# A change to a kernel

A Trainium2 kernel in raw Bass. Each change is traced through the code before it is run; then its result is given, and at the end why.

## The inputs

From the reference program:

~~~python
kernel_name = 'mk_decoder_preln_d4_seqx_r8_8ab293'
~~~

The reference program's inputs, by name, type and shape:

~~~text
x: float32 [2, 512, 128]
ctx_768: float32 [2, 32, 96]
L0_attn_Wq: float32 [128, 128]
L0_attn_Wk: float32 [128, 128]
L0_attn_Wv: float32 [128, 128]
L0_attn_Wo: float32 [128, 128]
L0_attn_q_scale: float32 [16]
L0_attn_k_scale: float32 [16]
L0_xattn_Wq: float32 [128, 128]
L0_xattn_bq: float32 [128]
L0_xattn_Wk: float32 [96, 128]
L0_xattn_bk: float32 [128]
L0_xattn_Wv: float32 [96, 128]
L0_xattn_bv: float32 [128]
L0_xattn_Wo: float32 [128, 128]
L0_xattn_bo: float32 [128]
L0_ffn_W_router: float32 [128, 4]
L0_ffn_W1: float32 [4, 128, 512]
L0_ffn_b1: float32 [4, 512]
L0_ffn_Wo: float32 [512, 128]
L0_ffn_bo: float32 [128]
L0_ffn_ln_gamma: float32 [128]
L0_ffn_ln_beta: float32 [128]
L1_attn_Wq: float32 [128, 128]
L1_attn_bq: float32 [128]
L1_attn_Wk: float32 [128, 128]
L1_attn_bk: float32 [128]
L1_attn_Wv: float32 [128, 128]
L1_attn_bv: float32 [128]
L1_attn_Wo: float32 [128, 128]
L1_attn_norm_w: float32 [8]
L1_xattn_Wq: float32 [128, 512]
L1_xattn_Wk: float32 [96, 512]
L1_xattn_Wv: float32 [96, 512]
L1_xattn_Wo: float32 [512, 128]
L1_xattn_bo: float32 [128]
L1_ffn_router_w: float32 [128, 9]
L1_ffn_router_b: float32 [9]
L1_ffn_w1: float32 [8, 128, 512]
L1_ffn_w2: float32 [8, 512, 128]
L2_attn_mask: bool [256, 256]
L2_attn_Wq: float32 [128, 128]
L2_attn_Wk: float32 [128, 128]
L2_attn_Wv: float32 [128, 128]
L2_attn_Wout: float32 [128, 128]
L2_xattn_Wq: float32 [128, 128]
L2_xattn_Wk: float32 [128, 96]
L2_xattn_Wv: float32 [128, 96]
L2_xattn_Wo: float32 [128, 128]
L2_xattn_bo: float32 [128]
L2_ffn_w_gate: float32 [512, 128]
L2_ffn_w_up: float32 [512, 128]
L2_ffn_w_down: float32 [128, 512]
L3_attn_qw: float32 [128, 128]
L3_attn_kw: float32 [128, 128]
L3_attn_vw: float32 [128, 128]
L3_attn_ow: float32 [128, 128]
L3_xattn_Wq: float32 [128, 128]
L3_xattn_bq: float32 [128]
L3_xattn_Wk: float32 [96, 128]
L3_xattn_bk: float32 [128]
L3_xattn_Wv: float32 [96, 128]
L3_xattn_bv: float32 [128]
L3_xattn_Wo: float32 [128, 128]
L3_xattn_bo: float32 [128]
L3_ffn_router_w: float32 [16, 128]
L3_ffn_router_bias: float32 [16]
L3_ffn_bank_mag: float32 [16, 128, 256]
L3_ffn_bank_freq: float32 [16, 128, 256]
L3_ffn_bank_phase: float32 [16, 256]
L3_ffn_bank_down: float32 [16, 256, 128]
L3_ffn_norm_w: float32 [128]
~~~

## The kernel

This version passes the check below. Parts that the changes do not touch are left out, as marked.

~~~python
import concourse.bass as bass
from concourse import mybir
from contextlib import ExitStack
F32 = mybir.dt.float32
BF16 = mybir.dt.bfloat16
ACT = mybir.ActivationFunctionType
ALU = mybir.AluOpType
AXIS = mybir.AxisListType
P = 128
BATCH, SEQ, D = 2, 512, 128
TILES = BATCH * SEQ // P
TPB = SEQ // P
# ... lines 13 to 15 left out
GH = 4
# ... lines 17 to 23 left out
KEYS, CTX_D = 32, 96
# ... lines 25 to 31 left out
class Signal:
    def __init__(self, handle):
        self.handle, self.base = handle, 0
    def at(self, n):
        return n + self.base
    def close(self, total):
        self.base += total
class Chain:
    def __init__(self, engine, signal):
        self.engine, self.paced, self.count = engine, signal, 0
# ... lines 42 to 62 left out
        self.psum = ctx.enter_context(nc.psum_tensor("psum", [P, 8, BANK], F32))
        self.bank = [self.psum[:, i, :] for i in range(8)]
# ... lines 65 to 109 left out
def norm_scalar(core, act):
    xnT_ps, xnT = core.sig("ln_xnT_ps"), core.sig("ln_xnT")
    for half in range(BATCH):
        act.wait_ge(xnT_ps.handle, xnT_ps.at(half + 1))
        act.copy(core.xnT[:, half * SEQ:(half + 1) * SEQ], core.bank[half][:, :]).then_inc(xnT.handle, 1)
def norm_close(core):
    for name, total in (("ln_stats", TILES), ("ln_aggr", TILES), ("ln_var_eps", BATCH), ("ln_rstd", BATCH),
                        ("ln_xn", TILES), ("ln_xnT_ps", BATCH), ("ln_xnT", BATCH)):
        core.sig(name).close(total)
# ... lines 119 to 123 left out
def attention(core, cfg, w, w_sem, qk, v, attn):
# ... lines 125 to 135 left out
    exp_done, masked, pv_done = sig("weights_exp"), sig("sa_masked"), sig("sa_pv")
# ... lines 137 to 142 left out
    S = 12 if cfg.causal else 16
# ... lines 144 to 156 left out
    E = GH
    stacks = nc.dram_tensor(f"{cfg.name}_stacks", (GROUPS // 2, 2, PARTS, 2, P // 4, SEQ), BF16).ap()
    PLACES = (((0, 3, 1), (3, 2, 1), (5, 1, 1)), ((1, 3, 2), (2, 2, 2), (0, 1, 1)))
    with ExitStack() as ctx:
# ... lines 161 to 165 left out
        split = sbuf("split", [P, 2, 3, SEQ], BF16)
# ... lines 167 to 179 left out
        probs = [sbuf(f"probs{i}", [P, GH, SEQ]) for i in range(3)]
# ... lines 181 to 197 left out
        def ring_order():
# ... lines 199 to 203 left out
            for g in range(GROUPS):
                for u in range(1, U + 1):
                    order += [("scores", *step) for step in steps_at(g, u)]
# ... lines 207 to 248 left out
        def store_part(sp, p, n):
            for kq in range(2):
                first, count, step = PLACES[1 - kq][n]
                rows = split[kq * STACK:(kq + 1) * STACK, p % 2, n:n + 1, :].to_broadcast([STACK, count, SEQ])
                places = stacks[p, kq, first:first + (count - 1) * step + 1:step, :, :, :]
# ... lines 254 to 268 left out
        def squares_of(b):
            return probs[1 + b][:, :, :].rearrange("p h s -> p (h s)")[:, 0:TPB * 2 * P]
# ... lines 271 to 280 left out
        def sum_squares(engine, link, b, done):
# ... lines 282 to 284 left out
            total = factor[:, few_of(b)].rearrange("p (x e) -> p x e", e=E)
# ... lines 286 to 290 left out
            link(engine.tensor_tensor(total, squares[:, :, 0, :], squares[:, :, 1, :], ALU.add))
# ... lines 292 to 322 left out
        def cosines_of_first():
            return probs[0][:, :, :].rearrange("p h s -> p (h s)")[:, 0:TPB * 2 * P]
# ... lines 325 to 370 left out
        def stack_parts(engine, link, src, to, left, high, mid, low, done):
# ... lines 372 to 376 left out
            link(engine.tensor_copy(first, src))
            engine.tensor_copy(places(high), thrice(high)).then_inc(done.handle, 1)
            link(engine.tensor_tensor(left, src, first, ALU.subtract))
# ... lines 380 to 392 left out
        def stack_queries(pool, link, p, half, pairs=slice(0, GH)):
# ... lines 394 to 417 left out
        def mask_weights(pool, g, u):
            kt, pair = divmod(u, 2)
            pool.wait_ge(exp_done.handle, exp_done.at(g * U + u + 1))
            at = probs[(g * TPB + kt) % 3][:, 2 * pair:2 * pair + 2, kt * P:(kt + 1) * P]
# ... lines 422 to 480 left out
        def wait_stacks(pe, g):
            if g == 0:
                for copied in first_copied:
                    pe.wait_ge(copied.handle, copied.at(1))
# ... lines 485 to 505 left out
        def scores_T(pe, g, u):
# ... lines 507 to 515 left out
            if g > 0 or u >= 2:
                pe.wait_ge(exp_done.handle, exp_done.at(g * U + u - 1))
# ... lines 518 to 524 left out
        def values(pe, g, kt):
            if cfg.causal:
                pe.wait_ge(masked.handle, masked.at(g * U + 2 * kt + 2))
            else:
                pe.wait_ge(exp_done.handle, exp_done.at(g * U + 2 * kt + 2))
# ... lines 530 to 534 left out
            for h in range(GH):
                last = pe.matmul(core.bank[6][32 * h:32 * h + 32, q_from:SEQ], v_now[g % 2][:, kt, h, :],
                                 probs[(g * TPB + kt) % 3][:, h, q_from:SEQ], start=kt == 0, stop=kt == TPB - 1,
# ... lines 538 to 546 left out
        def tensor_group(pe, g):
            for u in range(1, U + 1):
# ... lines 549 to 552 left out
                for step in steps_at(g, u):
                    scores(pe, *step)
# ... lines 555 to 564 left out
        def weights(act, g, u):
# ... lines 566 to 571 left out
            act.activation(probs[(g * TPB + kt) % 3][:, 2 * pair:2 * pair + 2, q_from:SEQ],
                           core.psum[:, b0:b0 + 2, 0:SEQ - q_from], ACT.Square if SQUARE else ACT.Exp, scale=cfg.scale)\
               .then_inc(exp_done.handle, 1)
# ... lines 575 to 596 left out
        def take_high(act, p):
# ... lines 598 to 603 left out
            act.copy(split[:, p % 2, 0, :], turned_bank(p)[:, :]).then_inc(high_done.handle, 1)
        def take_mid(act, p):
            act.wait_ge(rest_done.handle, rest_done.at(p))
            act.copy(split[:, p % 2, 1, :], remains[p % 2][:, :]).then_inc(mid_done.handle, 1)
        def copy_keys(act):
            act.wait_ge(first_ps.handle, first_ps.at(1))
            act.copy(kT[:, 0, 0, :, :], two_bytes(core.bank[6])).then_inc(first_copied[0].handle, 1)
# ... lines 611 to 613 left out
        def copy_shifted(act, g):
            wait_filled(act, ("q2", g, 0))
            act.copy(q2T[g % 2][:, :, :], two_bytes(ring_bank(("q2", g, 0)))).then_inc(q2_ready.handle, 1)
        def copy_output(engine, g):
# ... lines 618 to 620 left out
            else:
                engine.copy(oT[:, :], core.bank[6][:, :]).then_inc(o_copied.handle, 1)
# ... lines 623 to 635 left out
        def take_rest(dve, p):
# ... lines 637 to 639 left out
            dve.tensor_tensor(remains[p % 2][:, :], turned_bank(p)[:, :], split[:, p % 2, 0, :], ALU.subtract)\
               .then_inc(rest_done.handle, 1)
        def take_low(dve, p):
            dve.wait_ge(mid_done.handle, mid_done.at(p))
            dve.tensor_tensor(split[:, p % 2, 2, :], remains[p % 2][:, :], split[:, p % 2, 1, :], ALU.subtract)\
# ... lines 645 to 669 left out
        def vector_group(dve, link, g):
            for u in range(1, U + 1):
                for step in steps_at(g, u):
                    maxima(dve, *step)
# ... lines 674 to 807 left out
                    copy_output(dve, LAST)
                finish(dve, LAST)
                counts["dve"] = link.count
    norm_close(core)
    if SLOW:
        ready.close(BATCH)
    if NORMED:
        norm_in.close(1)
        squared_late.close(1)
        norm_out.close(BATCH)
    for s, total in ((proj, TILES), (evac, EVACS * TILES), (stack_k, 4 * STACKED), (first_ps, 2),
                     *[(copied, 1) for copied in first_copied],
                     (second_copied, 2), (turned, 1), (high_done, LATER), (rest_done, LATER),
                     (mid_done, LATER), (low_done, LATER), (ring_full, len(order)), (st_done, GROUPS * U),
                     (exp_done, GROUPS * U), (pv_done, GROUPS * TPB),
                     (o_copied, GROUPS), (o_done, GROUPS), (v_ready, GROUPS),
                     (filled, FILLS), (pool_chain, counts["pool"]), (dve_chain, counts["dve"]),
                     (parts_out, 16 * 6 * LATER), *[(one, LAYOUTS * 16) for one in laid_out]):
        s.close(total)
    if SQUARE:
        stack_q.close(4 * STACKED)
        tabled.close(3)
        cosines.close(1)
    else:
        for s, total in ((stack_q, STACKED * (GROUPS + 2)), (max_done, GROUPS * S), (shift, GROUPS), (q2_ready, GROUPS),
                         (inv_done, GROUPS)):
            s.close(total)
    if cfg.causal:
        masked.close(GROUPS * U)
def self_attention_out(core, cfg, w, attn):
    nc, sig = core.nc, core.sig
    ps, attnT_ready, done, added = sig("out_turned"), sig("xa_o"), sig("out_ps"), sig("out_added")
    with nc.sbuf_tensor(f"{cfg.name}_attnT", [P, TILES * P], F32) as attnT, nc.Block() as block:
        @block.tensor
        def _(pe):
            for b in range(BATCH):
                for t in range(TPB):
                    last = pe.transpose(core.bank[b][:, t * P:(t + 1) * P],
                                        attn[:, (b * TPB + t) * HG:(b * TPB + t + 1) * HG, :],
                                        core.ident)
                last.then_inc(ps.handle, 1)
            for b in range(BATCH):
                pe.wait_ge(attnT_ready.handle, attnT_ready.at(b + 1))
                for t in range(TPB):
                    at = (b * TPB + t) * P
                    last = pe.matmul(core.bank[2 + b][:, t * P:(t + 1) * P], attnT[:, at:at + P], w[:, W_OUT],
                                     start=True, stop=True)
                last.then_inc(done.handle, 1)
        @block.scalar
        def _(act):
            for b in range(BATCH):
                act.wait_ge(ps.handle, ps.at(b + 1))
                act.copy(attnT[:, b * SEQ:(b + 1) * SEQ], core.bank[b][:, :]).then_inc(attnT_ready.handle, 1)
        @block.vector
        def _(dve):
            if cfg.residual_normed:
                dve.tensor_tensor(core.x[:, :, :], core.x[:, :, :], core.xn[:, :, :], ALU.add)\
                   .then_inc(added.handle, 1)
                dve.wait_ge(added.handle, added.at(1))
            for b in range(BATCH):
                dve.wait_ge(done.handle, done.at(b + 1))
                xb = core.x[:, b * TPB:(b + 1) * TPB, :]
                dve.tensor_tensor(xb, xb, core.bank[2 + b][:, :].rearrange("p (t d) -> p t d", t=TPB),
                                  ALU.add).then_inc(added.handle, 1)
    ps.close(BATCH)
    attnT_ready.close(BATCH)
    done.close(BATCH)
    added.close(BATCH + (1 if cfg.residual_normed else 0))
def self_attention(core, cfg, w, w_sem):
    with core.nc.sbuf_tensor(f"{cfg.name}_qk", [P, GROUPS // 2, TPB, 2 * SLOTS * DH], F32) as qk, \
            core.nc.sbuf_tensor(f"{cfg.name}_v", [P, GROUPS, TPB, GH * DH], F32) as v, \
            core.nc.sbuf_tensor(f"{cfg.name}_attn", [P, TILES * HG, GH * DH], F32) as attn:
        attention(core, cfg, w, w_sem, qk, v, attn)
# ... lines 881 to 886 stand in the diff
        self.heads_per_chunk = P // dh
        self.prob_chunks = heads * KEYS // P
        self.scale = dh ** -0.5
        self.per_chunk = self.heads_per_chunk * KEYS
        self.from_x = not biased
        at, self.cols = 0, {}
        for part, width in (("wq", self.inner), ("wo", self.inner), ("bo", D), ("bq", self.chunks),
                            ("bk", self.chunks), ("bv", self.inner)):
            if part in ("bq", "bk", "bv") and not biased:
                continue
            if part == "bv":
                width = self.chunks
            self.cols[part] = slice(at, at + width)
            at += width
def prepare_context(core, cfgs, w, w_sem, ctx_w, ctx_sem):
    nc, sig = core.nc, core.sig
    k_done, v_done, k_chain, v_chain = sig("cx_k"), sig("cx_v"), sig("dve_chain"), sig("pool_chain")
    v_copied, k_made, v_made, folded, copied = (sig("cx_v_copied"), sig("cx_k_made"), sig("cx_v_made"), sig("cx_folded"),
                                                sig("cx_copied"))
    ctxT = ctx_w[:, 0:BATCH * KEYS]
    wk, wv, rows_at, at, chunk = {}, {}, {}, BATCH * KEYS, 0
    for cfg in cfgs:
        wk[cfg.name] = ctx_w[:, at:at + cfg.inner]
        wv[cfg.name] = ctx_w[:, at + cfg.inner:at + 2 * cfg.inner]
        rows_at[cfg.name] = slice(chunk, chunk + cfg.chunks)
        at += 2 * cfg.inner
        chunk += cfg.chunks
    CHUNKS = chunk
    BANKS = (2, 4, 5, 2)
    k_ps, v_ps = [core.bank[n].rearrange("p (c s) -> p c s", s=BATCH * KEYS) for n in range(2)]
    from_x = [cfg for cfg in cfgs if cfg.from_x]
    counts = {}
    with ExitStack() as ctx:
        def sbuf(name, shape):
            return ctx.enter_context(nc.sbuf_tensor(f"cx_{name}", shape, F32))
        k_rows, v_rows = [sbuf(name, [P, CHUNKS, BATCH * KEYS]) for name in ("k_rows", "v_rows")]
        k_heads = {cfg.name: sbuf(f"{cfg.name}_k", [P, cfg.chunks, BATCH, cfg.per_chunk]) for cfg in from_x}
        v_heads = {cfg.name: sbuf(f"{cfg.name}_v", [P, cfg.chunks, BATCH, cfg.per_chunk]) for cfg in cfgs}
        def heads_on_diagonal(engine, cfg, to, rows):
            mask = core.const[f"head_mask{cfg.dh}"][:, 0:cfg.heads_per_chunk]
            src = rows[:, rows_at[cfg.name], :].rearrange("p c (b k) -> p (c b) k", k=KEYS)
            hc = cfg.heads_per_chunk
            return engine.tensor_tensor(to.rearrange("p c b (h k) -> p (c b) h k", h=hc), spread(src, 2, hc),
                                        spread(spread(mask, 1, cfg.chunks * BATCH), 3, KEYS), ALU.mult)
        def score_rows(cfg):
            return core.score_w[cfg.name][:, :, :].unsqueeze(1)
        def value_block(cfg, b, c):
            at = BANKS[cfgs.index(cfg)]
            bank = core.bank[at] if cfg.prob_chunks < 4 else core.bank[at + b]
            first = 0 if cfg.prob_chunks == 4 else b * cfg.prob_chunks * D
            if cfg.chunks == 1:
                return [(bank[:, first + k * D:first + (k + 1) * D], v_heads[cfg.name][:, 0, b, k * P:(k + 1) * P], {})
                        for k in range(cfg.prob_chunks)]
            per_block = P // cfg.per_chunk
            k, row = c // per_block, c % per_block * cfg.per_chunk
            return [(bank[row:row + cfg.per_chunk, first + k * D:first + (k + 1) * D], v_heads[cfg.name][:, c, b, :],
                     dict(tile_position=(0, row)))]
        with nc.Block() as block:
            @block.tensor
            def _(pe):
                pe.wait_ge(ctx_sem, 16)
                for ps, weights, done in ((k_ps, wk, k_done), (v_ps, wv, v_done)):
                    for cfg in cfgs:
                        for c in range(cfg.chunks):
                            last = pe.matmul(ps[:, rows_at[cfg.name].start + c, :],
                                             weights[cfg.name][:, c * P:(c + 1) * P], ctxT, start=True, stop=True)
                    last.then_inc(done.handle, 1)
                for n, cfg in enumerate(cfgs):
                    pe.wait_ge(w_sem[cfg.name], 16)
                    pe.wait_ge(v_made.handle, v_made.at(n + 1))
                    if n == len(cfgs) - 1:
                        pe.wait_ge(copied.handle, copied.at(1))
                    for b in range(BATCH):
# ... lines 960 to 965 left out
                    pe.wait_ge(k_made.handle, k_made.at(n + 1))
                    for b in range(BATCH):
                        for c in range(cfg.chunks):
                            at = b * cfg.heads * KEYS + c * cfg.per_chunk
                            last = pe.matmul(core.bank[6 + n][:, at:at + cfg.per_chunk],
                                             w[cfg.name][:, cfg.cols["wq"]][:, c * D:(c + 1) * D],
                                             k_heads[cfg.name][:, c, b, :], start=True, stop=True)
                    last.then_inc(folded.handle, 1)
            @block.scalar
            def _(act):
                act.wait_ge(v_done.handle, v_done.at(1))
                act.copy(v_rows[:, :, :], v_ps[:, 0:CHUNKS, :]).then_inc(v_copied.handle, 1)
                for n, cfg in enumerate(cfgs):
                    act.wait_ge(folded.handle, folded.at(n + 1))
                    to = core.value_w[cfg.name][:, :, :, :].rearrange("p b k d -> p (b k d)")
                    if cfg.prob_chunks == 4:
                        at = BANKS[n]
                        act.copy(to.rearrange("p (a s) -> p a s", a=2), core.psum[:, at:at + 2, :])\
                           .then_inc(copied.handle, 1)
                    else:
                        act.copy(to, core.bank[BANKS[n]][:, 0:BATCH * cfg.prob_chunks * D]).then_inc(copied.handle, 1)
                for n, cfg in enumerate(from_x):
                    act.wait_ge(folded.handle, folded.at(len(cfgs) + n + 1))
                    act.copy(core.score_w[cfg.name][:, :, :].rearrange("p b s -> p (b s)"),
                             core.bank[6 + n][:, 0:BATCH * cfg.heads * KEYS]).then_inc(copied.handle, 1)
            @block.gpsimd
            def _(pool):
                link = Chain(pool, v_chain)
                pool.wait_ge(core.consts_loaded, 16)
                pool.wait_ge(v_copied.handle, v_copied.at(1))
                for cfg in cfgs:
                    if cfg.biased:
                        rows = v_rows[:, rows_at[cfg.name], :]
                        bias = w[cfg.name][:, cfg.cols["bv"]]
                        pool.wait_ge(w_sem[cfg.name], 16)
                        link(pool.tensor_tensor(rows, rows, spread(bias, 2, BATCH * KEYS), ALU.add))
                    heads_on_diagonal(pool, cfg, v_heads[cfg.name][:, :, :, :], v_rows).then_inc(v_made.handle, 1)
                counts["pool"] = link.count
            @block.vector
            def _(dve):
                link = Chain(dve, k_chain)
                dve.wait_ge(core.consts_loaded, 16)
                dve.wait_ge(k_done.handle, k_done.at(1))
                for cfg in cfgs:
                    pack, cols = w[cfg.name], cfg.cols
                    rows = rows_at[cfg.name]
                    if cfg.biased:
                        dve.wait_ge(w_sem[cfg.name], 16)
                        bk = pack[:, cols["bk"]]
                        link.begin(dve.tensor_scalar(k_rows[:, rows, :], k_ps[:, rows, :], bk, cfg.scale, ALU.add, ALU.mult))
                    else:
                        link.begin(dve.tensor_scalar(k_rows[:, rows, :], k_ps[:, rows, :], cfg.scale, None, ALU.mult))
                link.finish()
                for cfg in from_x:
                    heads_on_diagonal(dve, cfg, k_heads[cfg.name][:, :, :, :], k_rows).then_inc(k_made.handle, 1)
                for cfg in cfgs:
                    if not cfg.from_x:
                        link.begin(heads_on_diagonal(dve, cfg, score_rows(cfg), k_rows))
                link.finish()
                counts["dve"] = link.count
    for s, total in ((k_done, 1), (v_done, 1), (v_copied, 1), (k_made, len(from_x)), (v_made, len(cfgs)),
                     (folded, len(cfgs) + len(from_x)), (copied, len(cfgs) + len(from_x)), (k_chain, counts["dve"]),
                     (v_chain, counts["pool"])):
        s.close(total)
def cross_attention(core, cfg, w, w_sem):
    nc, sig = core.nc, core.sig
    H, PK = cfg.heads, cfg.prob_chunks
    q_ps, q_ready, s_ps, clip_done, minus_max = (sig("xa_q_ps"), sig("q_ready"), sig("scores_ps"), sig("xa_clip"),
                                                 sig("xa_minus_max"))
    top_done, x_biased = sig("xa_top"), sig("xa_x_biased")
    exp_done, inv_done, prob, pT_ps, pT_ready = (sig("weights_exp"), sig("weights_inv"), sig("xa_prob"), sig("xa_pT_ps"),
                                                 sig("xa_pT"))
    o_ready, out_ps, out_read, chain = sig("xa_o"), sig("out_ps"), sig("out_added"), sig("dve_chain")
# ... lines 1039 to 1045 stand in the diff
            return ctx.enter_context(nc.sbuf_tensor(f"{cfg.name}_{name}", shape, dt))
        qT = core.xnT if cfg.from_x else sbuf("qT", [P, TILES * P])
        clipped = sbuf("clipped", [P, 2, WIDTH])
        top = sbuf("top", [P, TILES, H])
        probs = sbuf("probs", [P, TILES, H, KEYS])
        sums = sbuf("sums", [P, TILES, H])
        inv = sbuf("inv", [P, TILES, H])
        pT = sbuf("pT", [P, PK, TILES * P])
        if cfg.guarded:
            answers = sbuf("answers", [P, TILES, D])
            odd = sbuf("odd", [P, TILES * H])
            odd_rows = sbuf("odd_rows", [P, 1])
            verdict = sbuf("verdict", [P, 1])
            means = sbuf("means", [P, BATCH * D])
            share = sbuf("share", [P, P])
        def by_head(at):
            return at.rearrange("p (h k) -> p h k", h=H)
        def queries(pe, half):
            pe.wait_ge(xnT.handle, xnT.at(half + 1))
            pe.matmul(core.bank[2 + half], w[:, cols["wq"]], core.xnT[:, half * SEQ:(half + 1) * SEQ],
                      start=True, stop=True).then_inc(q_ps.handle, 1)
        def scores(pe, t):
            b = t // TPB
            if cfg.from_x:
                pe.wait_ge(xnT.handle, xnT.at(b + 1))
# ... lines 1071 to 1077 stand in the diff
        def probs_T(pe, t):
            if t == 0:
                pe.wait_ge(xnT.handle, xnT.at(BATCH))
            pe.wait_ge(prob.handle, prob.at(t + 1))
            if t >= 2:
                pe.wait_ge(pT_ready.handle, pT_ready.at(t - 1))
            for k in range(PK):
                last = pe.transpose(core.bank[t % 2][:, k * P:(k + 1) * P],
                                    probs[:, t, k * 4:(k + 1) * 4, :].rearrange("p h k -> p (h k)"), core.ident)
            last.then_inc(pT_ps.handle, 1)
        def answer_ps(t):
            if cfg.guarded:
                return core.bank[2 + t // TPB][:, t % TPB * D:(t % TPB + 1) * D]
            return core.bank[4 + t % 2][:, 0:D]
        def head_answers(pe, t):
            pe.wait_ge(pT_ready.handle, pT_ready.at(t + 1))
            if cfg.guarded and t == 0:
                pe.wait_ge(q_ready.handle, q_ready.at(BATCH))
            if not cfg.guarded and t >= 2:
                pe.wait_ge(out_read.handle, out_read.at(t - 1))
            for k in range(PK):
                last = pe.matmul(answer_ps(t), pT[:, k, t * P:(t + 1) * P], value_w[:, t // TPB, k, :],
                                 start=k == 0, stop=k == PK - 1)
            last.then_inc(out_ps.handle, 1)
        def project_queries(act, half):
            act.wait_ge(q_ps.handle, q_ps.at(half + 1))
            at = cols["bq"].start
            act.activation(qT[:, half * SEQ:(half + 1) * SEQ], core.bank[2 + half], ACT.Identity, bias=w[:, at:at + 1])\
               .then_inc(q_ready.handle, 1)
        def maxima(dve, link, t):
            dve.wait_ge(s_ps.handle, s_ps.at(t + 1))
            src = core.bank[6 + t % 2][:, 0:WIDTH]
            if cfg.guarded:
                if t >= 2:
                    dve.wait_ge(minus_max.handle, minus_max.at(t - 1))
                dve.tensor_scalar(clipped[:, t % 2, :], src, -1e4, 1e4, ALU.max, ALU.min)\
# ... lines 1114 to 1124 stand in the diff
            dve.reciprocal(inv[:, t, :], sums[:, t, :]).then_inc(inv_done.handle, 1)
        def add(dve, t):
            if t == 0:
                dve.wait_ge(x_biased.handle, x_biased.at(1))
            dve.wait_ge(out_ps.handle, out_ps.at(t + 1))
            dve.tensor_tensor(core.x[:, t, :], core.x[:, t, :], answer_ps(t), ALU.add)\
               .then_inc(out_read.handle, 1)
        def replace(dve, link):
            all_sums = sums[:, :, :].rearrange("p t h -> p (t h)")
            link(dve.tensor_tensor(odd[:, :], all_sums, all_sums, ALU.not_equal))
            dve.tensor_reduce(odd_rows[:, :], odd[:, :], AXIS.X, ALU.max).then_inc(nan_in.handle, 1)
            dve.wait_ge(nan_ps.handle, nan_ps.at(1))
            link.begin(dve.tensor_copy(verdict[:, :], core.bank[6][:, 0:1]))
            link.begin(dve.tensor_copy(means[:, :], core.bank[7][:, 0:BATCH * D]))
            link.finish()
            dve.wait_ge(x_biased.handle, x_biased.at(1))
            flag = verdict[:, 0:1].bitcast(mybir.dt.uint32)
            for b in range(BATCH):
                dve.wait_ge(o_ready.handle, o_ready.at(b + 1))
                for t in range(b * TPB, (b + 1) * TPB):
                    link.begin(dve.copy_predicated(answers[:, t, :], flag.to_broadcast([P, D]),
                                                   means[:, b * D:(b + 1) * D]))
            link.finish()
            for b in range(BATCH):
                of = slice(b * TPB, (b + 1) * TPB)
                dve.tensor_tensor(core.x[:, of, :], core.x[:, of, :], answers[:, of, :], ALU.add).then_inc(replaced.handle, 1)
        with nc.Block() as block:
            @block.tensor
            def _(pe):
                norm_tensor(core, pe)
                pe.wait_ge(w_sem, 16)
                if not cfg.from_x:
                    queries(pe, 0)
                for step in range(STEPS):
                    if step == 2 and not cfg.from_x:
# ... lines 1160 to 1169 stand in the diff
                    for b in range(BATCH):
                        for k in range(PK):
                            last = pe.matmul(core.bank[7][:, b * D:(b + 1) * D], share[:, :], value_w[:, b, k, :],
                                             start=k == 0, stop=k == PK - 1)
                    last.then_inc(nan_ps.handle, 1)
            @block.gpsimd
            def _(pool):
                norm_gpsimd(core, pool)
                pool.wait_ge(core.sig("ln_xn").handle, core.sig("ln_xn").at(TILES))
# ... lines 1179 to 1192 stand in the diff
            @block.scalar
            def _(act):
                norm_scalar(core, act)
                if not cfg.from_x:
                    project_queries(act, 0)
# ... lines 1198 to 1209 stand in the diff
                           .then_inc(pT_ready.handle, 1)
                if cfg.guarded:
                    for b in range(BATCH):
                        act.wait_ge(out_ps.handle, out_ps.at((b + 1) * TPB))
                        act.copy(answers[:, b * TPB:(b + 1) * TPB, :],
                                 core.bank[2 + b].rearrange("p (t d) -> p t d", t=TPB)).then_inc(o_ready.handle, 1)
            @block.vector
            def _(dve):
                norm_vector(core, dve)
                link = Chain(dve, chain)
                if cfg.guarded:
                    link(dve.memset(share[:, :], 1.0 / KEYS))
# ... lines 1222 to 1231 stand in the diff
                count[0] = link.count
    norm_close(core)
    for s, total in ((s_ps, TILES), (minus_max, TILES), (inv_done, TILES), (top_done, TILES), (x_biased, 1),
                     (exp_done, TILES), (prob, TILES), (pT_ps, TILES), (pT_ready, TILES), (out_ps, TILES),
                     (chain, count[0])):
        s.close(total)
# ... lines 1238 to 1245 stand in the diff
def first_of_largest(dve, link, onehot, scores, iota, tmp, top):
    n = scores.shape[2]
    indices = spread(iota[:, 0:n], 1, TILES)
    link(dve.tensor_reduce(top, scores, AXIS.X, ALU.max))
    link(dve.tensor_tensor(tmp, scores, spread(top, 2, n), ALU.is_lt))
    link(dve.scalar_tensor_tensor(tmp, tmp, BIG_INDEX, indices, ALU.mult, ALU.add))
    link(dve.tensor_reduce(top, tmp, AXIS.X, ALU.min))
    link(dve.tensor_tensor(onehot, tmp, spread(top, 2, n), ALU.is_equal))
def router_tensor(core, pe, router, n, done, bank=2):
    xnT = core.sig("ln_xnT")
    for t in range(TILES):
        if t % TPB == 0:
            pe.wait_ge(xnT.handle, xnT.at(t // TPB + 1))
        last = pe.matmul(core.bank[bank][:, t * n:(t + 1) * n], core.xnT[:, t * P:(t + 1) * P], router,
                         start=True, stop=True)
    last.then_inc(done.handle, 1)
L0_EXPERTS, L0_INNER = 4, 512
L0F = {"router": slice(0, 4), "w1": slice(4, 2052), "wo": slice(2052, 2564), "bo": slice(2564, 2692),
       "gamma": slice(2692, 2820), "beta": slice(2820, 2948)}
def expert_feed_forward(core, w, w_sem, b1, b1_sem):
    nc, sig = core.nc, core.sig
    E, C = L0_EXPERTS, L0_INNER // P
    logits_ps, picked, masked = sig("ff_logits"), sig("ff_picked"), sig("ff_masked")
    mT_ps, mT_ready, oT_ps, oT_ready = sig("ff_mT_ps"), sig("ff_mT"), sig("ff_oT_ps"), sig("ff_oT")
    h_ps, h_ready, y_ps = sig("ff_h_ps"), sig("ff_h"), sig("ff_y_ps")
    var_eps, rstd, chain = sig("ff_var_eps"), sig("ff_rstd"), sig("dve_chain")
    count = [0]
    with ExitStack() as ctx:
        def sbuf(name, shape, dt=F32):
            return ctx.enter_context(nc.sbuf_tensor(f"l0_ffn_{name}", shape, dt))
        onehot = sbuf("onehot", [P, TILES, E])
        tmp = sbuf("tmp", [P, TILES, E])
        top = sbuf("top", [P, TILES])
        masked_x = sbuf("masked_x", [P, E, TILES, D])
        masked_xT = sbuf("masked_xT", [P, E, TILES * P])
        onehotT = sbuf("onehotT", [E, TILES * P])
        hT = sbuf("hT", [P, C, TILES * P])
        y = sbuf("y", [P, TILES, D])
        y_stats = sbuf("y_stats", [P, TILES, 6])
        y_mv = sbuf("y_mv", [P, TILES, 2])
        y_var = sbuf("y_var", [P, TILES])
        y_rstd = sbuf("y_rstd", [P, TILES])
        with nc.Block() as block:
            @block.tensor
            def _(pe):
                norm_tensor(core, pe)
                pe.wait_ge(w_sem, 16)
                router_tensor(core, pe, w[:, L0F["router"]], E, logits_ps)
                pe.wait_ge(picked.handle, picked.at(1))
                for b in range(BATCH):
                    for t in range(TPB):
                        last = pe.transpose(core.bank[2 + b][0:E, t * P:(t + 1) * P],
                                            onehot[:, b * TPB + t, :], core.ident)
                    last.then_inc(oT_ps.handle, 1)
                for e in range(E):
                    pe.wait_ge(masked.handle, masked.at(e + 1))
                    for b in range(BATCH):
                        n = e * BATCH + b
                        if n >= 2:
                            pe.wait_ge(mT_ready.handle, mT_ready.at(n - 1))
                        for t in range(TPB):
                            last = pe.transpose(core.bank[b][:, t * P:(t + 1) * P],
                                                masked_x[:, e, b * TPB + t, :], core.ident)
                        last.then_inc(mT_ps.handle, 1)
                pe.wait_ge(mT_ready.handle, mT_ready.at(E * BATCH))
                pe.wait_ge(oT_ready.handle, oT_ready.at(BATCH))
                pe.wait_ge(b1_sem, 16)
                for c in range(C):
                    for b in range(BATCH):
                        n = c * BATCH + b
                        if n >= 4:
                            pe.wait_ge(h_ready.handle, h_ready.at(n - 3))
# ... lines 1318 to 1340 left out
            def _(act):
                norm_scalar(core, act)
                for b in range(BATCH):
                    act.wait_ge(oT_ps.handle, oT_ps.at(b + 1))
                    act.copy(onehotT[:, b * SEQ:(b + 1) * SEQ], core.bank[2 + b][0:E, :])\
                       .then_inc(oT_ready.handle, 1)
                for n in range(L0_EXPERTS * BATCH):
                    e, b = divmod(n, BATCH)
                    act.wait_ge(mT_ps.handle, mT_ps.at(n + 1))
                    act.copy(masked_xT[:, e, b * SEQ:(b + 1) * SEQ], core.bank[b]).then_inc(mT_ready.handle, 1)
# ... lines 1351 to 1390 left out
    for s, total in ((logits_ps, 1), (picked, 1), (masked, E), (mT_ps, E * BATCH), (mT_ready, E * BATCH),
                     (oT_ps, BATCH), (oT_ready, BATCH), (h_ps, C * BATCH), (h_ready, C * BATCH), (y_ps, BATCH),
                     (var_eps, 1), (rstd, 1), (chain, count[0])):
        s.close(total)
L1_EXPERTS, L1_INNER = 8, 512
L1F = {"router": slice(0, 9), "bias": slice(9, 18)}
def gated_experts(core, w, w_sem, w1_dram, w2_dram, later_w, later_sem):
    nc, sig = core.nc, core.sig
    sums_in, sums_ps, wq_ready = sig("ff_sums"), sig("ff_sums_ps"), sig("ff_wq")
    E, N, C = L1_EXPERTS, L1_EXPERTS + 1, L1_INNER // P
# ... lines 1401 to 1404 left out
    with ExitStack() as ctx:
# ... lines 1406 to 1410 left out
        probs = sbuf("probs", [P, TILES, N])
# ... lines 1412 to 1476 left out
        with nc.Block() as block:
# ... lines 1478 to 1506 left out
            def _(act):
                norm_scalar(core, act)
                act.wait_ge(exp_in.handle, exp_in.at(1))
                act.activation(probs[:, :, :], probs[:, :, :], ACT.Exp).then_inc(exp_out.handle, 1)
# ... lines 1511 to 1516 left out
            def _(dve):
# ... lines 1518 to 1523 left out
                dve.tensor_tensor(probs[:, :, :], rest[:, :, :], spread(top[:, :], 2, N), ALU.subtract)\
                   .then_inc(exp_in.handle, 1)
                dve.wait_ge(exp_out.handle, exp_out.at(1))
                link(dve.tensor_reduce(top[:, :], probs[:, :, :], AXIS.X, ALU.add))
                link(dve.reciprocal(top[:, :], top[:, :]))
                link(dve.tensor_tensor(probs[:, :, :], probs[:, :, :], spread(top[:, :], 2, N), ALU.mult))
                first, second = choice[:, 0], choice[:, 1]
                first_of_largest(dve, link, first, probs[:, :, :], core.const["iota"], tmp[:, :, :], top[:, :])
                link(dve.scalar_tensor_tensor(rest[:, :, :], first, -BIG_INDEX, probs[:, :, :], ALU.mult, ALU.add))
                first_of_largest(dve, link, second, rest[:, :, :], core.const["iota"], tmp[:, :, :], top[:, :])
                link(dve.tensor_tensor(tmp[:, :, :], first, second, ALU.add))
                link(dve.tensor_tensor(gates[:, :, :], tmp[:, :, :], probs[:, :, :], ALU.mult))
# ... lines 1536 to 1544 left out
    for s, total in ((logits_ps, 1), (exp_in, 1), (exp_out, 1), (sums_in, 1), (sums_ps, 1), (wq_ready, 3), (w1_in[0], 16 * E // 2), (w1_in[1], 16 * E // 2),
                     (w2_in[0], 16 * E // 2), (w2_in[1], 16 * E // 2), (up_ps, E * C), (h_ready, E * C),
                     (y_ps, E * BATCH), (y_read, E * BATCH), (chain, count[0])):
        s.close(total)
L2_INNER = 512
L2F = {"gate": slice(0, 512), "up": slice(512, 1024), "down": slice(1024, 1536)}
def quantised_feed_forward(core):
# ... lines 1552 to 1559 left out
    with ExitStack() as ctx:
# ... lines 1561 to 1577 left out
        def scales(dve, link, top, scale, unit, src):
            link(dve.tensor_reduce(top, src, AXIS.X, ALU.max, apply_absolute_value=True))
# ... lines 1580 to 1583 left out
        def quantise(dve, link, scale, src, rounded_at, dst, ready):
            tiles = src.shape[1]
            for t in range(tiles):
                link.begin(dve.tensor_scalar(rounded_at[:, t], src[:, t], scale[:, t:t + 1], MAGIC, ALU.mult, ALU.add))
# ... lines 1588 to 1605 left out
        def hidden_T(act, t):
            act.wait_ge(hT_ps.handle, hT_ps.at(t + 1))
            act.copy(hqT[:, t, :, :], core.bank[6 + t % 2].bitcast(BF16)[:, 0:L2_INNER]
# ... lines 1609 to 1614 left out
        with nc.Block() as block:
# ... lines 1616 to 1642 left out
            def _(act):
                norm_scalar(core, act)
                for b in range(BATCH):
                    act.wait_ge(xT_ps.handle, xT_ps.at(b + 1))
                    act.copy(xqT[:, b * SEQ:(b + 1) * SEQ], core.bank[b].bitcast(BF16)[:, 0:SEQ])\
# ... lines 1648 to 1686 left out
    for s, total in ((x_gate_ready, 1), (xq_ready, TILES), (xT_ps, BATCH), (xT_ready, BATCH),
                     (gu_ps, TILES), (gate_ready, TILES), (gu_read, TILES), (hq_ready, TILES), (hT_ps, TILES),
                     (hT_ready, TILES), (y_ps, TILES), (scaled, TILES), (chain, count[0])):
        s.close(total)
# ... lines 1691 to 1698 left out
def routed_experts(core, w, w_sem, up_dram, down_dram, out):
    nc, sig = core.nc, core.sig
    N, B = L3_EXPERTS, L3_BLOCKS
# ... lines 1702 to 1705 left out
    STEPS = len(blocks_of)
# ... lines 1707 to 1716 left out
    exp_done, ln_done, z_done, u_done, k_done, block_known = sig("ff_exp"), sig("ff_ln"), sig("ff_z"), sig("ff_u"), sig("ff_k"), sig("ff_block_known")
# ... lines 1718 to 1724 left out
    rows = nc.dram_tensor("l3_ffn_rows", (TILES * P, D), F32).ap()
    answers = nc.dram_tensor("l3_ffn_answers", ((PAIRS + B) * P, D), F32).ap()
    with ExitStack() as ctx:
# ... lines 1728 to 1749 left out
        before = sbuf("before", [P, N])
        through = sbuf("through", [P, N])
# ... lines 1752 to 1866 left out
        def copy_xT(act, s):
# ... lines 1868 to 1870 left out
            act.copy(xT[s % 2][:, 0:width(s)], core.bank[6][:, 0:width(s)]).then_inc(xT_ready.handle, 1)
        def log_of_one_plus_exp(act, s):
# ... lines 1873 to 1875 left out
            act.activation(at, at, ACT.Exp, scale=-1.0).then_inc(exp_done.handle, 1)
            act.wait_ge(exp_done.handle, exp_done.at(s + 1))
# ... lines 1878 to 1927 left out
        def largest(dve, link, k, src):
            link(dve.tensor_reduce(best[:, k, :], src, AXIS.X, ALU.max))
            link(dve.tensor_tensor(tmp[:, :, :], src, spread(best[:, k, :], 2, N), ALU.is_lt))
# ... lines 1931 to 1952 left out
            link(dve.tensor_tensor(square[:, :, :], w[:, L3F["earlier"]].rearrange("p (a b) -> p a b", a=N),
                                   spread(further[:, :], 1, N), ALU.mult))
# ... lines 1955 to 2035 left out
        with nc.Block() as block_:
            @block_.sync
            def _(sp):
                def fixed(s):
                    return list(blocks_of[s])
                first_named = next(s for s in range(STEPS) if blocks_of[s][-1] >= N)
# ... lines 2042 to 2048 left out
                for s in range(2, STEPS):
# ... lines 2050 to 2068 left out
            def _(pe):
# ... lines 2070 to 2079 left out
                for s in range(STEPS):
                    if s + 1 < STEPS:
                        freq(pe, s + 1)
                    if s + 2 < STEPS:
                        block_T(pe, s + 2)
                    if s + 1 < STEPS:
# ... lines 2086 to 2088 left out
                down(pe, STEPS - 1)
            @block_.gpsimd
            def _(pool):
# ... lines 2092 to 2097 left out
                for s in range(STEPS):
                    take(pool, s)
                pool.wait_ge(targets.handle, targets.at(1))
                for s in range(STEPS):
# ... lines 2102 to 2107 left out
            def _(act):
                norm_scalar(core, act)
                act.wait_ge(exp_in.handle, exp_in.at(1))
                act.activation(gap[:, :], gap[:, :], ACT.Exp).then_inc(exp_out.handle, 1)
                copy_xT(act, 0)
                copy_xT(act, 1)
                for s in range(STEPS):
# ... lines 2115 to 2118 left out
                    if s + 2 < STEPS:
                        copy_xT(act, s + 2)
                sines(act, STEPS - 1)
# ... lines 2122 to 2126 left out
            def _(dve):
# ... lines 2128 to 2137 left out
                for s in range(STEPS):
                    softplus(dve, s)
                    turns(dve, link, s)
                    if s + 1 < STEPS:
# ... lines 2142 to 2146 left out
                copy_y(dve, STEPS - 2)
                times_sine(dve, STEPS - 1)
                copy_y(dve, STEPS - 1)
# ... lines 2150 to 2158 left out
    at, layout = 0, {}
# ... lines 2160 to 2168 left out
def decoder(nc, x_in, consts, packs, streamed, out):
    with ExitStack() as ctx:
        core = Core(nc, ctx)
        layout, n_consts = constants_layout()
        const = core.sbuf("constants", [P, n_consts], F32)
        core.const = {name: const[:, cols] for name, cols in layout.items()}
        core.ident, core.keep_k = core.const["ident"], core.const["keep_k"]
        core.rope_cos, core.rope_sin = core.const["rope_cos"], core.const["rope_sin"]
        core.rope_half_cos, core.rope_half_sin = core.const["rope_half_cos"], core.const["rope_half_sin"]
        core.ident_bf_t = core.sbuf("ident_bf", [P, P], BF16)
        core.mask_q_t = core.sbuf("mask_q_bf", [P, P], BF16)
        core.mask_k_t = core.sbuf("mask_k_bf", [P, P], BF16)
        core.mask_halves = core.sbuf("mask_halves_bf", [P, 2, P], BF16)
        core.ident_halves = core.sbuf("ident_halves_bf", [P, STACK], BF16)
        core.ident_bf, core.mask_q, core.mask_k = core.ident_bf_t[:, :], core.mask_q_t[:, :], core.mask_k_t[:, :]
        loaded = ctx.enter_context(nc.semaphore("inputs_loaded"))
        made = ctx.enter_context(nc.semaphore("constants_made"))
        core.consts_loaded = ctx.enter_context(nc.semaphore("consts_loaded"))
# ... lines 2187 to 2190 left out
        core.score_w, core.value_w = {}, {}
        for cfg in CROSS:
            core.score_w[cfg.name] = core.sbuf(f"{cfg.name}_score_w", [P, BATCH, cfg.heads * KEYS], F32)
            core.value_w[cfg.name] = core.sbuf(f"{cfg.name}_value_w", [P, BATCH, cfg.prob_chunks, D], F32)
        core.turned = ctx.enter_context(ExitStack())
        core.kT = core.turned.enter_context(nc.sbuf_tensor("heads_kT", [P, 3, 2, 2, SEQ], BF16))
        core.qT = core.turned.enter_context(nc.sbuf_tensor("heads_qT", [P, 3, 2, 2, SEQ], BF16))
# ... lines 2198 to 2203 left out
        core.load_rest = load_rest
        pool_filled = core.sig("sa_filled").handle
        core.sig("sa_filled").close(4)
# ... lines 2207 to 2242 left out
CROSS = [CrossAttention("l0_xattn", 16, 8, True, True), CrossAttention("l1_xattn", 8, 64, False, False),
         CrossAttention("l2_xattn", 4, 32, False, False), CrossAttention("l3_xattn", 16, 8, True, False)]
# ... lines 2245 to 2248 left out
def run_layers(core, w, w_sem, streamed, out):
# ... lines 2250 to 2260 left out
    core.wq = quantised.enter_context(core.nc.sbuf_tensor("l2_ffn_wq", [P, 3, 512], BF16))
    core.weight_means = quantised.enter_context(core.nc.sbuf_tensor("l2_ffn_means", [P, 3], F32))
# ... lines 2263 to 2267 left out
    quantised.close()
    attend(3)
    core.turned.close()
# ... lines 2271 to 2317 left out
def packed(inputs):
# ... lines 2319 to 2339 left out
    by_layer = {"l0_xattn": ("L0_xattn_", False), "l1_xattn": ("L1_xattn_", False), "l2_xattn": ("L2_xattn_", True),
                "l3_xattn": ("L3_xattn_", False)}
    packs["context"] = [ctx[b].T for b in range(BATCH)]
    for cfg in CROSS:
# ... lines 2344 to 2389 left out
~~~

## The check

Each version is built for the chip and then run in the instruction-level simulator with its race detector on. The run must end, and the outputs must be finite and agree with the reference within bounds. A version can fail by a data race, a semaphore race, a deadlock, NaN or inf, wrong values, a read of memory that it has not written, or a refusal by the build. The simulator fills memory that was never written with NaN and refuses most reads of bytes that still belong to an earlier tile. The race detector takes semaphore waits and drains, with what follows from them, as order. Queue order serves between TensorE's matmuls and transposes, except in the row-tile case below; on another engine it does not order a compute instruction's write after an earlier compute instruction's read, whatever the distance. It also counts as data races, when nothing orders them, two engines on one PSUM bank and 32-partition quadrant, reads included; two matmuls from different row tiles of one tiling mode into one bank and quadrant; and two Pool instructions in which different Q7 cores both read or both write the same 16 partitions, the cores being counted from each operand's start partition. A wait on an engine's compute instruction covers its earlier compute instructions. Most reads of SBUF or PSUM bytes last written under another tensor's name are refused, padding included.

## Change 1, to the kernel above

~~~diff
--- before.py
+++ after.py
@@ -881,6 +881,7 @@
         self_attention_out(core, cfg, w, attn)
 class CrossAttention:
     def __init__(self, name, heads, dh, biased, guarded):
+        self.split = name in ("l1_xattn", "l2_xattn")
         self.name, self.heads, self.dh, self.biased, self.guarded = name, heads, dh, biased, guarded
         self.inner = heads * dh
         self.chunks = self.inner // P
@@ -1039,7 +1040,9 @@
     nan_in, nan_ps, replaced, xnT = sig("xa_nan_in"), sig("xa_nan_ps"), sig("xa_replaced"), sig("ln_xnT")
     score_w, value_w, cols = core.score_w[cfg.name], core.value_w[cfg.name], cfg.cols
     WIDTH = H * KEYS
-    STEPS = TILES + 3
+    LAG = 1 if cfg.split else 0
+    STEPS = TILES + 3 + LAG
+    copied = cfg.guarded or cfg.split
     count = [0]
     with ExitStack() as ctx:
         def sbuf(name, shape, dt=F32):
@@ -1071,7 +1074,7 @@
             else:
                 pe.wait_ge(q_ready.handle, q_ready.at(b + 1))
             if t >= 2:
-                read = clip_done if cfg.guarded else minus_max
+                read = clip_done if copied else minus_max
                 pe.wait_ge(read.handle, read.at(t - 1))
             pe.matmul(core.bank[6 + t % 2][:, 0:WIDTH], qT[:, t * P:(t + 1) * P], score_w[:, b, :],
                       start=True, stop=True).then_inc(s_ps.handle, 1)
@@ -1114,11 +1117,22 @@
                    .then_inc(clip_done.handle, 1)
                 dve.wait_ge(clip_done.handle, clip_done.at(t + 1))
                 src = clipped[:, t % 2, :]
+            if cfg.split:
+                dve.wait_ge(clip_done.handle, clip_done.at(t + 1))
+                src = clipped[:, t % 2, :]
             dve.tensor_reduce(top[:, t, :], by_head(src), AXIS.X, ALU.max).then_inc(top_done.handle, 1)
-            if not cfg.guarded:
+            if not copied:
                 dve.wait_ge(top_done.handle, top_done.at(t + 1))
                 dve.tensor_tensor(probs[:, t, :, :], by_head(src), spread(top[:, t, :], 2, KEYS), ALU.subtract)\
                    .then_inc(minus_max.handle, 1)
+        def copy_scores(act, t):
+            act.wait_ge(s_ps.handle, s_ps.at(t + 1))
+            if t >= 2:
+                act.wait_ge(minus_max.handle, minus_max.at(t - 1))
+            act.copy(clipped[:, t % 2, :], core.bank[6 + t % 2][:, 0:WIDTH]).then_inc(clip_done.handle, 1)
+        def exponential(act, t):
+            act.wait_ge(minus_max.handle, minus_max.at(t + 1))
+            act.activation(probs[:, t, :, :], probs[:, t, :, :], ACT.Exp).then_inc(exp_done.handle, 1)
         def inverse_sums(dve, link, t):
             dve.wait_ge(exp_done.handle, exp_done.at(t + 1))
             link(dve.tensor_reduce(sums[:, t, :], probs[:, t, :, :], AXIS.X, ALU.add))
@@ -1160,10 +1174,10 @@
                         queries(pe, 1)
                     if step < TILES:
                         scores(pe, step)
-                    if 0 <= step - 2 < TILES:
-                        probs_T(pe, step - 2)
-                    if 0 <= step - 3 < TILES:
-                        head_answers(pe, step - 3)
+                    if 0 <= step - LAG - 2 < TILES:
+                        probs_T(pe, step - LAG - 2)
+                    if 0 <= step - LAG - 3 < TILES:
+                        head_answers(pe, step - LAG - 3)
                 if cfg.guarded:
                     pe.wait_ge(nan_in.handle, nan_in.at(1))
                     pe.matmul(core.bank[6][:, 0:1], core.ones[:, :], odd_rows[:, :], start=True, stop=True)
@@ -1179,14 +1193,14 @@
                 pool.wait_ge(w_sem, 16)
                 pool.tensor_tensor(core.x[:, :, :], core.x[:, :, :], spread(w[:, cols["bo"]], 1, TILES), ALU.add)\
                     .then_inc(x_biased.handle, 1)
-                for step in range(TILES + 1):
-                    if cfg.guarded and step < TILES:
+                for step in range(TILES + 1 + LAG):
+                    if copied and step < TILES:
                         pool.wait_ge(top_done.handle, top_done.at(step + 1))
                         pool.tensor_tensor(probs[:, step, :, :], by_head(clipped[:, step % 2, :]),
                                            spread(top[:, step, :], 2, KEYS), ALU.subtract)\
                             .then_inc(minus_max.handle, 1)
-                    if step >= 1:
-                        t = step - 1
+                    if step >= 1 + LAG:
+                        t = step - LAG - 1
                         pool.wait_ge(inv_done.handle, inv_done.at(t + 1))
                         pool.tensor_tensor(probs[:, t, :, :], probs[:, t, :, :], spread(inv[:, t, :], 2, KEYS),
                                            ALU.mult).then_inc(prob.handle, 1)
@@ -1198,12 +1212,12 @@
                 for step in range(STEPS):
                     if step == 2 and not cfg.from_x:
                         project_queries(act, 1)
-                    if step < TILES:
-                        act.wait_ge(minus_max.handle, minus_max.at(step + 1))
-                        act.activation(probs[:, step, :, :], probs[:, step, :, :], ACT.Exp)\
-                           .then_inc(exp_done.handle, 1)
-                    if 0 <= step - 2 < TILES:
-                        t = step - 2
+                    if cfg.split and step < TILES:
+                        copy_scores(act, step)
+                    if 0 <= step - LAG < TILES:
+                        exponential(act, step - LAG)
+                    if 0 <= step - LAG - 2 < TILES:
+                        t = step - LAG - 2
                         act.wait_ge(pT_ps.handle, pT_ps.at(t + 1))
                         act.copy(pT[:, :, t * P:(t + 1) * P],
                                  core.bank[t % 2][:, 0:PK * P].rearrange("p (k c) -> p k c", k=PK))\
@@ -1222,10 +1236,10 @@
                 for step in range(STEPS):
                     if step < TILES:
                         maxima(dve, link, step)
-                    if 0 <= step - 1 < TILES:
-                        inverse_sums(dve, link, step - 1)
-                    if not cfg.guarded and step >= 3:
-                        add(dve, step - 3)
+                    if 0 <= step - LAG - 1 < TILES:
+                        inverse_sums(dve, link, step - LAG - 1)
+                    if not cfg.guarded and step >= 3 + LAG:
+                        add(dve, step - LAG - 3)
                 if cfg.guarded:
                     dve.wait_ge(inv_done.handle, inv_done.at(TILES))
                     replace(dve, link)
@@ -1238,8 +1252,10 @@
     if not cfg.from_x:
         q_ps.close(BATCH)
         q_ready.close(BATCH)
+    if copied:
+        clip_done.close(TILES)
     if cfg.guarded:
-        for s, total in ((clip_done, TILES), (nan_in, 1), (nan_ps, 1), (replaced, BATCH), (o_ready, BATCH)):
+        for s, total in ((nan_in, 1), (nan_ps, 1), (replaced, BATCH), (o_ready, BATCH)):
             s.close(total)
     else:
         out_read.close(TILES)
~~~

### Trace

**Step 1. The diff, hunk by hunk.**
- Hunk 1: `self.split` is true for `l1_xattn` and `l2_xattn`.
- Hunk 2: `LAG` is 1 for split layers, so `STEPS` is 12 with `TILES` = 8; `copied = cfg.guarded or cfg.split`.
- Hunk 3: PE `scores` paces banks 6/7 by `clip_done` when `copied`.
- Hunk 4: `maxima` reads `clipped` when split; the DVE subtraction stays only when not `copied`; `copy_scores` and `exponential` are new on ScalarE.
- Hunk 5: PE lags `probs_T` and `head_answers` by `LAG`.
- Hunk 6: Pool subtracts when `copied`; its product lags.
- Hunk 7: ScalarE order becomes copy(s), exp(s-1), pT copy(s-3).
- Hunk 8: DVE order becomes maxima(s), inverse_sums(s-2), add(s-4).
- Hunk 9: `clip_done.close(TILES)` moves under `copied`.

**Step 2. Which layers change.** l0 is guarded and not split: `copied` is true and `LAG` is 0, so each condition reduces to the old one and `exponential(act, step)` holds the same two lines. l3 is neither: `read` is `minus_max`, the DVE subtraction stays, and Pool only multiplies. Only l1 (H = 8, `WIDTH` 256, `PK` 2) and l2 (H = 4, `WIDTH` 128, `PK` 1) differ. Both have `biased` false, so `qT` is `core.xnT`.

**Step 3. Names and operands.** `clip_done` is `sig("xa_clip")`, bound for every layer. `clipped = sbuf("clipped", [P, 2, WIDTH])` is allocated for every layer, so there is no growth. The copy goes from `core.bank[6 + t % 2][:, 0:WIDTH]` to `clipped[:, t % 2, :]`: [128, 256] or [128, 128], fp32 on both sides, PSUM to SBUF on ScalarE, a legal pair. Pool's operands `probs`, `clipped` and `top` are all in SBUF, as the Trainium skill's PSUM page demands in saying that GpSimd cannot access PSUM. `by_head` gives [128, 8, 32] or [128, 4, 32], matching `probs[:, step, :, :]` and the spread `top`.

**Step 4. Do banks 6 and 7 collide?** `scores(0)` and `scores(1)` write banks 6 and 7 with no pacing wait, each at its first use in this block. `scores(2)` waits `clip_done.at(1)`, which is the completion of copy 0, the reader of bank 6. `scores(7)` waits `at(6)`, copy 5, the reader of bank 7. Has DVE kept a read of these banks? `src` is first set to the bank, but the `cfg.split` branch replaces it before `tensor_reduce`, and no operation lies between. ScalarE is therefore the sole reader, and each copy waits `s_ps.at(t + 1)`. The two engines alternate on each bank.

**Step 5. `clipped`, two slots.** Write: copy(t). Readers: the DVE reduce, after `clip_done.at(t + 1)`, and the Pool subtraction, after `top_done.at(step + 1)`. Can copy(2) overwrite slot 0 early? It waits `minus_max.at(1)`, Pool's subtraction 0, and Pool itself waited `top_done.at(1)`, the DVE reduce 0. Both reads are ordered before the write. Copy(3) waits `at(2)` and copy(7) waits `at(6)`, subtraction 5, in slot 1. The write-after-write between copies t-2 and t follows from the same chain, since reduce t-2 had waited for copy t-2. Pool's read of fresh `clipped` is ordered through DVE: copy, `clip_done`, reduce, `top_done`.

**Step 6. `probs[:, t]`.** Pool writes it (`minus_max`), `exponential` waits `minus_max.at(t + 1)` and rewrites it (`exp_done`), and `inverse_sums` waits `exp_done.at(t + 1)`, sums it and then increments `inv_done` on the reciprocal. Is DVE's reduce finished before Pool's product? `link(...)` wraps the reduce and `inv_done` sits on the later reciprocal; a wait on an engine's compute instruction covers its earlier compute instructions. Pool's product waits `inv_done.at(t + 1)`. `probs_T` waits `prob.at(t + 1)`. The removed DVE self-wait on `top_done` went with its subtraction, and Pool takes that wait over. Nothing reads `probs` before Pool's first write.

**Step 7. Loop ends.** PE: 12 steps, `probs_T` at steps 3..10 and `head_answers` at 4..11, eight each. Pool: `range(10)`, subtraction at 0..7, product for `t = step - 2` at 2..9, giving 0..7. ScalarE: copies 0..7, exponentials at 1..8, pT copies at 3..10. DVE: maxima 0..7, sums at 2..9, `add` at 4..11, giving t 0..7. Every signal of these loops reaches its closed total of 8.

**Step 8. Is there a wait cycle?** First trips: PE scores 0 and 1; ScalarE copy 0, then copy 1, which needs no `minus_max`; DVE reduces 0; Pool subtracts 0; ScalarE exponential 0 in step 1. Step 2: copy 2 needs subtraction 0, and exponential 1 needs subtraction 1, which needs reduce 1 in DVE step 1. DVE step 2: reduce 2 needs copy 2, the first operation of ScalarE step 2; sums 0 needs exponential 0 from step 1.

Middle trip, s = 5: PE scores 5 needs copy 3 (ScalarE step 3). `probs_T(2)` needs product 2 in Pool step 4, hence sums 2 in DVE step 4, hence exponential 2 in ScalarE step 3. ScalarE's pT copy 2 in step 5 needs `probs_T(2)`, PE step 5. `head_answers(1)` needs pT copy 1, ScalarE step 4. DVE `add(1)` needs `head_answers(1)`.

Does Pool hold a later subtraction behind a product? Subtraction 5 follows product 2 of Pool step 4, which needs sums 2 in DVE step 4, behind reduce 4 and so behind copy 4; copy 4 needs subtraction 2, already past. Exponential 5 in ScalarE step 6 needs only subtraction 5. Each need points to an earlier step, or earlier in the chain of the same step.

Last trip, step 11: PE `head_answers(7)` needs pT copy 7 of ScalarE step 10; `add(7)` follows.

**Step 9. Banks 0/1 and 4/5.** `probs_T(t)` still waits `pT_ready.at(t - 1)` from t = 2, and at t = 0 `xnT.at(BATCH)`, which covers the norm's reads of banks 0 and 1. `head_answers` keeps `out_read.at(t - 1)`; answers 2 on bank 4 waits `add(0)`. The lag leaves the index pairing unchanged.

**Step 10. Semaphore accounting.** `clip_done` rises by 8 in l0, l1 and l2, and `if copied` closes exactly those. Without the moved close, l2's waits would pass on stale counts; with it, the base is 8 in l1 and 16 in l2. Within a layer each of `clip_done`, `top_done` and `minus_max` has one incrementing engine. The incrementing engine changes between layers, at separate `nc.Block`s; how a Block ends is not printed, though `minus_max` already moved from Pool in l0 to DVE in l1.

**Step 11. Values.** Scores, maximum, subtraction and exponential are the same fp32 operations without the clamp, as in the old l1/l2 path. Pool's fp32 subtraction raises no range concern.

**Step 12. Weighing.** No printed line leaves an access unordered, a wait unreachable or a count off. The riskiest new access is copy(t) overwriting `clipped[:, t % 2, :]` while Pool or DVE may still read it; `act.wait_ge(minus_max.handle, minus_max.at(t - 1))` closes it, for DVE through Pool's `top_done` wait. The forecast is a pass.

Verdict before the run: it passes the check (chance of passing: 92 in 100).

### Result

The version passed the check. It also gave the right result on a Trainium2 chip.

## Why change 1 passed

A near version failed with a data race:

~~~text
PsumBankConflict: PSUM bank conflict (core 0): Activation READ(psum) and the earlier DVE READ(psum) both use PSUM bank 6, partitions 0-31, and nothing orders them: the earlier instruction is DVE instruction #471 and engine Activation is only synchronized with DVE instructions through #470.
Prior Instruction I-4694 : DVE TensorReduce wait:S[scores_ps]>=137 out=[dt.float32@l1_xattn_top_set:[[64, 128], [1, 8]]] in=[dt.float32@psum_set+3072:[[4096, 128], [32, 8], [1, 32]]] op=AluOpType.max axis=AxisListType.X  update:S[xa_top]++1
[cut]
~~~

From that version to this one:

~~~diff
--- before.py
+++ after.py
@@ -1077,6 +1077,4 @@
                 read = clip_done if copied else minus_max
                 pe.wait_ge(read.handle, read.at(t - 1))
-                if cfg.split:
-                    pe.wait_ge(top_done.handle, top_done.at(t - 1))
             pe.matmul(core.bank[6 + t % 2][:, 0:WIDTH], qT[:, t * P:(t + 1) * P], score_w[:, b, :],
                       start=True, stop=True).then_inc(s_ps.handle, 1)
@@ -1118,4 +1116,7 @@
                 dve.tensor_scalar(clipped[:, t % 2, :], src, -1e4, 1e4, ALU.max, ALU.min)\
                    .then_inc(clip_done.handle, 1)
+                dve.wait_ge(clip_done.handle, clip_done.at(t + 1))
+                src = clipped[:, t % 2, :]
+            if cfg.split:
                 dve.wait_ge(clip_done.handle, clip_done.at(t + 1))
                 src = clipped[:, t % 2, :]
@@ -1195,6 +1196,4 @@
                 for step in range(TILES + 1 + LAG):
                     if copied and step < TILES:
-                        if cfg.split:
-                            pool.wait_ge(clip_done.handle, clip_done.at(step + 1))
                         pool.wait_ge(top_done.handle, top_done.at(step + 1))
                         pool.tensor_tensor(probs[:, step, :, :], by_head(clipped[:, step % 2, :]),
~~~

The easiest place to break was PSUM banks 6 and 7, now read by ScalarE's `act.copy(clipped[:, t % 2, :], core.bank[6 + t % 2][:, 0:WIDTH])`. In `maxima`, `src` starts as that same bank. The lines under `if cfg.split:`, `dve.wait_ge(clip_done.handle, clip_done.at(t + 1))` and `src = clipped[:, t % 2, :]`, move the DVE reduce to SBUF, so ScalarE is the bank's only reader.

The near version lacks those two lines. Its `tensor_reduce` for l1 read bank 6 (the message's `psum_set+3072`) after `scores_ps` alone, the same signal the copy waits on. The message names the pair: an Activation read and an earlier DVE read of bank 6, partitions 0-31, unordered. Its added PE wait on `top_done` and Pool wait on `clip_done` ordered later writers and readers, not these two reads.

The deciding rule comes from the PSUM skill page and the message: two engines on one bank and 32-partition quadrant collide, reads against reads included. The page measured ScalarE-read with VectorE-read raising the error on trn2. The near version on a chip: not run.

The two `clipped` slots hold too: copy t waits `minus_max.at(t - 1)`, and Pool's subtraction had waited for the DVE reduce through `top_done`.

The trace in hindsight. Step 4 decided it: it asked "Has DVE kept a read of these banks?" and closed it with the replaced `src`, the exact fault of the near version. Recounted: `STEPS` 12, Pool `range(10)`, eight trips per lagged loop, `clip_done` bases 8 and 16; all agree. Step 10 rested partly on how a Block ends, which is not printed, and said so; the pass settles in the simulator the doubt about `clip_done` changing its incrementing engine between layers.

To carry over. When a change gives a second engine a read of a PSUM bank, check that the old reader's operand really moved to the SBUF copy behind a wait on that copy, or that something orders the two reads, since two engines' unordered reads of one bank and quadrant also conflict.
